# Last-head schedule of the normaliser broadcasts in both attention phases

A Trainium2 kernel in raw Bass for eight cores, reviewed for correctness before it was run.

## The reference

~~~python
import numpy as np
import jax
import jax.numpy as jnp
def _softmax(x, axis=-1):
    return jax.nn.softmax(x, axis=axis)
def _gelu(x):
    return jax.nn.gelu(x, approximate=True)
def _silu(x):
    return jax.nn.silu(x)
def _sigmoid(x):
    return jax.nn.sigmoid(x)
def _layernorm(x, axis=-1, eps=1e-5):
    m = jnp.mean(x, axis=axis, keepdims=True)
    v = jnp.var(x, axis=axis, keepdims=True)
    return (x - m) / jnp.sqrt(v + eps)
def _scatter_add(tgt, idx, src, axis=0):
    return tgt.at[idx].add(src)
def _segment_sum(src, seg, n):
    return jax.ops.segment_sum(src, seg, n)
kernel_name = 'mk_seq_postln_d1_jaxref_2048_37e4fd'
def setup_inputs(seed: int = 0):
    np.random.seed(seed)
    _w = jnp.asarray
    def _L0_attn_setup():
        import jax, jax.numpy as jnp
        import numpy as np
        D_MODEL = 2048
        HEADS = 16
        HEAD_DIM = D_MODEL // HEADS
        key = jax.random.key(seed)
        k1, k2, k3 = jax.random.split(key, 3)
        B, S = (1, 2048)
        x = jax.random.normal(k1, (B, S, D_MODEL), dtype=jnp.float32)
        Wqkv_w = jax.random.normal(k2, (D_MODEL + 2 * HEAD_DIM, D_MODEL), dtype=jnp.float32) * D_MODEL ** (-0.5)
        Wqkv_b = jnp.zeros((D_MODEL + 2 * HEAD_DIM,), dtype=jnp.float32)
        out_w = jax.random.normal(k3, (D_MODEL, D_MODEL), dtype=jnp.float32) * D_MODEL ** (-0.5)
        out_b = jnp.zeros((D_MODEL,), dtype=jnp.float32)
        return {'x': x, 'Wqkv_w': Wqkv_w, 'Wqkv_b': Wqkv_b, 'out_w': out_w, 'out_b': out_b}
    _L0_attn_in = _L0_attn_setup()
    def _L0_ffn_setup():
        import jax, jax.numpy as jnp
        import numpy as np
        N_HEAD = 16
        N_EMBD = 2048
        R = 8
        HEAD_DIM = N_EMBD // N_HEAD
        D_STD = HEAD_DIM - R
        THRESHOLD = 0.1
        B, T = (4, 1024)
        key = jax.random.key(seed)
        k1, k2, k3, k4, k5 = jax.random.split(key, 5)
        fused_dim = 2 * N_HEAD * D_STD + N_EMBD + 2 * N_HEAD * R
        x = jax.random.normal(k1, (B, T, N_EMBD), dtype=jnp.float32)
        Wa = jax.random.normal(k2, (N_EMBD, fused_dim), dtype=jnp.float32) * 0.02
        Wp = jax.random.normal(k3, (N_EMBD, N_EMBD), dtype=jnp.float32) * 0.02
        w_std = jax.random.uniform(k4, (N_HEAD,), dtype=jnp.float32, minval=0.3, maxval=0.7)
        w_rec = jax.random.uniform(k5, (N_HEAD,), dtype=jnp.float32)
        return {'x': x, 'Wa': Wa, 'Wp': Wp, 'w_std': w_std, 'w_rec': w_rec}
    _L0_ffn_in = _L0_ffn_setup()
    _d = {
        "L0_attn_x": _L0_attn_in["x"],
        "L0_attn_Wqkv_w": _L0_attn_in["Wqkv_w"],
        "L0_attn_Wqkv_b": _L0_attn_in["Wqkv_b"],
        "L0_attn_out_w": _L0_attn_in["out_w"],
        "L0_attn_out_b": _L0_attn_in["out_b"],
        "L0_ffn_Wa": _L0_ffn_in["Wa"],
        "L0_ffn_Wp": _L0_ffn_in["Wp"],
        "L0_ffn_w_std": _L0_ffn_in["w_std"],
        "L0_ffn_w_rec": _L0_ffn_in["w_rec"],
    }
    _x0 = _d["L0_attn_x"]
    _d["L0_attn_x"] = jax.random.normal(jax.random.fold_in(jax.random.key(seed), 1), (8, 2048, 2048), dtype=_x0.dtype)
    del _x0
    return _d
def reference(L0_attn_x, L0_attn_Wqkv_w, L0_attn_Wqkv_b, L0_attn_out_w, L0_attn_out_b, L0_ffn_Wa, L0_ffn_Wp, L0_ffn_w_std, L0_ffn_w_rec):
    def _L0_attn_ref(x, Wqkv_w, Wqkv_b, out_w, out_b):
        import jax, jax.numpy as jnp
        import numpy as np
        D_MODEL = 2048
        HEADS = 16
        HEAD_DIM = D_MODEL // HEADS
        B, S, _ = x.shape
        qkv = jnp.einsum('bsd,ed->bse', x, Wqkv_w) + Wqkv_b
        q = qkv[..., :D_MODEL]
        k = qkv[..., D_MODEL:D_MODEL + HEAD_DIM]
        v = qkv[..., D_MODEL + HEAD_DIM:]
        q = q.reshape(B, S, HEADS, HEAD_DIM)
        scale = 1.0 / np.sqrt(HEAD_DIM)
        scores = jnp.einsum('bqhd,bkd->bhqk', q, k) * scale
        min_val = jnp.finfo(scores.dtype).min
        causal = jnp.tril(jnp.ones((S, S), dtype=bool))
        scores = jnp.where(causal[None, None], scores, min_val)
        attn = jax.nn.softmax(scores, axis=-1)
        ctx = jnp.einsum('bhqk,bkd->bqhd', attn, v)
        ctx = ctx.reshape(B, S, D_MODEL)
        out = jnp.einsum('bsd,ed->bse', ctx, out_w) + out_b
        return out
    def _L0_ffn_ref(x, Wa, Wp, w_std, w_rec):
        import jax, jax.numpy as jnp
        import numpy as np
        N_HEAD = 16
        N_EMBD = 2048
        R = 8
        HEAD_DIM = N_EMBD // N_HEAD
        D_STD = HEAD_DIM - R
        THRESHOLD = 0.1
        B, T = (4, 1024)
        Bx, Tx, C = x.shape
        H, D, Ds, r = (N_HEAD, HEAD_DIM, D_STD, R)
        s_std = jnp.sqrt(jnp.clip(w_std, 1e-08, None))
        s_rec = jnp.sqrt(jnp.clip(w_rec, 1e-08, None))
        col_scale = jnp.concatenate([jnp.repeat(s_std, Ds), jnp.repeat(s_std, Ds), jnp.ones((C,), dtype=x.dtype), jnp.repeat(s_rec, r), jnp.repeat(s_rec, r)])
        Wb = Wa * col_scale[None, :]
        fused = x @ Wb
        q_std_end = H * Ds
        k_std_end = q_std_end + H * Ds
        v_end = k_std_end + C
        q_low_end = v_end + H * r
        def heads(t, d):
            return t.reshape(Bx, Tx, H, d).transpose(0, 2, 1, 3)
        Q_std = heads(fused[..., :q_std_end], Ds)
        K_std = heads(fused[..., q_std_end:k_std_end], Ds)
        V = heads(fused[..., k_std_end:v_end], D)
        Q_low = heads(fused[..., v_end:q_low_end], r)
        K_low = heads(fused[..., q_low_end:], r)
        use_ra = (w_rec > THRESHOLD)[None, :, None, None]
        q_tail = jnp.where(use_ra, K_low, Q_low)
        k_tail = jnp.where(use_ra, Q_low, K_low)
        Qf = jnp.concatenate([Q_std, q_tail], axis=-1)
        Kf = jnp.concatenate([K_std, k_tail], axis=-1)
        scale = 1.0 / jnp.sqrt(jnp.asarray(D, dtype=x.dtype))
        scores = jnp.einsum('bhtd,bhsd->bhts', Qf, Kf) * scale
        causal = jnp.tril(jnp.ones((Tx, Tx), dtype=bool))
        scores = jnp.where(causal[None, None], scores, jnp.finfo(scores.dtype).min)
        attn = jax.nn.softmax(scores, axis=-1)
        out = jnp.einsum('bhts,bhsd->bhtd', attn, V)
        y = out.transpose(0, 2, 1, 3).reshape(Bx, Tx, C)
        return y @ Wp
    x = L0_attn_x
    x = _layernorm(x + _L0_attn_ref(x, L0_attn_Wqkv_w, L0_attn_Wqkv_b, L0_attn_out_w, L0_attn_out_b), axis=-1)
    x = _layernorm(x + _L0_ffn_ref(x, L0_ffn_Wa, L0_ffn_Wp, L0_ffn_w_std, L0_ffn_w_rec), axis=-1)
    return x
~~~

## The kernel before

This version failed with a data race:

~~~text
RaceCondition: Single-core race (core 0)
WRITE(rb1_1_98) without proper synchronization with prior op WRITE(rb1_1_98) that updates a1bc1 to 240, but this WRITE only waited on a1bc1 >= 224. Both are SDMA packets (numbered per (queue, engine) ring, over the whole run, in the order their producers registered them): prior is packets on HWDGE queue of SP (qSPDynamicHW) engines 0,1,2,3,4,5,6,7,8,9,10,11,12,13,14,15 (#77 on engine 0); current is packets on HWDGE queue of SP (qSPDynamicHW) engines 0,1,2,3,4,5,6,7,8,9,10,11,12,13,14,15 (#79 on engine 0): same ring (engine 0), but no packet from #77 up to (not including) #79 carries DMB or WB, [cut]
Prior Instruction I-19933 :  SP DMACopy out=[dt.float32@rb1_1_98_set:[[512, 128], [1, 512]]] in=[dt.float32@rr_res_set+29184:[[0, 128], [1, 512]]] queue=qSPDynamicHW mode=Copy oob_is_err=True cce_op=AluOpType.bypass single_packet=False ant_dge_precooked=True  update:S[a1bc1]+=16
Current Instruction I-19936 :  SP DMACopy out=[dt.float32@rb1_1_98_set:[[512, 128], [1, 512]]] in=[dt.float32@rr_res_set+30208:[[0, 128], [1, 512]]] queue=qSPDynamicHW mode=Copy oob_is_err=True cce_op=AluOpType.bypass single_packet=False ant_dge_precooked=True  update:S[a1bc3]+=16
~~~

Parts that the change does not touch are left out, as marked.

~~~python
import math
import contextlib
from collections import deque
import numpy as np
import concourse.bass as bass
import concourse.mybir as mybir
from concourse.bass_utils import run_bass_kernel_spmd
F32 = mybir.dt.float32
BF16 = mybir.dt.bfloat16
AF = mybir.ActivationFunctionType
ALU = mybir.AluOpType
AX = mybir.AxisListType
S = 2048
D = 2048
H = 16
NCH = D // 128
NJ = S // 128
NW = S // 512
ISQ = 1.0 / math.sqrt(128.0)
EPS = 1e-5
ENGINES = ("tensor", "vector", "scalar", "gpsimd", "sync")
CONST0 = 16928
# ... lines 23 to 27 left out
class Prog:
# ... lines 29 to 37 left out
    def do(self, eng, fn, waits=(), inc=None, inc_by=1):
        flat = []
        for t in waits:
            if t is None:
                continue
            if isinstance(t, list):
                flat.extend(x for x in t if x is not None)
            else:
                flat.append(t)
        tokv = None
# ... lines 48 to 53 left out
    def pe(self, fn, waits=(), inc=True):
        return self.do("tensor", fn, waits=waits, inc="mm" if inc else None)
    def ve(self, fn, waits=()):
        return self.do("vector", fn, waits=waits, inc="ve")
# ... lines 58 to 65 left out
    def emit(self):
        nc = self.nc
        with contextlib.ExitStack() as es:
            handles = {n: es.enter_context(nc.semaphore(n)) for n in self.counts}
# ... lines 70 to 93 left out
STEPS = head_steps()
NST = len(STEPS)
WIN_END = [max(i for i, s in enumerate(STEPS) if s[0] == w) for w in range(NW)]
WIN_BEG = [min(i for i, s in enumerate(STEPS) if s[0] == w) for w in range(NW)]
# ... lines 98 to 103 left out
def build_program():
    nc = bass.Bass("TRN2", target_bir_lowering=False)
    x_d = nc.dram_tensor("x", [S, D], F32, kind="ExternalInput")
    xT_d = nc.dram_tensor("xT", [NW, 128, NCH, 512], F32, kind="ExternalInput")
    wq_d = nc.dram_tensor("wq", [18, 128, NCH * 128], F32, kind="ExternalInput")
    bqk_d = nc.dram_tensor("bqk", [128, 18], F32, kind="ExternalInput")
    bv_d = nc.dram_tensor("bv", [128, 128], F32, kind="ExternalInput")
    wo_d = nc.dram_tensor("wo", [4, H, 128, 512], F32, kind="ExternalInput")
    bo_d = nc.dram_tensor("bo", [128, D], F32, kind="ExternalInput")
    wqk_d = nc.dram_tensor("wqk", [H, 2, 128, NCH * 128], F32, kind="ExternalInput")
    wv_d = nc.dram_tensor("wv", [H // 2, 128, NCH * 256], F32, kind="ExternalInput")
    wp_d = nc.dram_tensor("wp", [4, H, 128, 512], F32, kind="ExternalInput")
    csel_d = nc.dram_tensor("csel", [128, H], F32, kind="ExternalInput")
    wrec_d = nc.dram_tensor("wrecb", [128, H], F32, kind="ExternalInput")
    out_d = nc.dram_tensor("out", [S, D], F32, kind="ExternalOutput")
    x2_d = nc.dram_tensor("x2_res", [S, D], F32, kind="Internal")
    rr_d = nc.dram_tensor("rr_res", [2 * H, NW, 512], F32, kind="Internal")
    P = Prog(nc)
# ... lines 122 to 124 left out
    def const(name, shape, dt):
        size = 4 if dt == F32 else 2
        for n in shape[1:]:
            size *= n
# ... lines 129 to 176 left out
    q2 = [row("q2_0", 4096, S, BF16), row("q2_1", 24576, S, BF16)]
    v2 = [row(f"v2_{i}", 8192 + 4096 * i, S, BF16) for i in range(3)]
    pt2 = [row(f"pt2_{i}", 28672 + 2048 * i, 1024, BF16) for i in range(4)]
    acc2 = row("acc2", 36864, 1024, F32)
    hi2 = row("hi2", 40960, 512, BF16)
    lo2 = row("lo2", 41984, 512, BF16)
    cf2 = [row(f"cf2_{i}", 43008 + 2048 * i, 512, F32) for i in range(5)]
    rb2 = [row("rb2", 53248, 512, F32)]
    r42 = row("r42", 55296, 512, F32)
    root = contextlib.ExitStack()
    def ps(name, cols):
        return root.enter_context(nc.psum_tensor(name, [128, cols], F32))
    s_ps = [ps("s_ps0", 1024), ps("s_ps1", 1024)]
    pj = [ps("pj0", 512), ps("pj1", 512)]
    c_ps = ps("c_ps", 512)
    l_ps = ps("l_ps", 512)
    banks = [pj[0][:, :], pj[1][:, :], s_ps[0][:, 0:512], s_ps[0][:, 512:1024],
             s_ps[1][:, 0:512], s_ps[1][:, 512:1024], c_ps[:, :], l_ps[:, :]]
    bank_free = [None] * 8
    pj_free = [None, None]
    pj_turn = [0]
    def next_pj():
        b = pj_turn[0] % 2
        pj_turn[0] += 1
        return b
    tok_small = [P.dma("sync", "ini0", bqk[:, :], bqk_d[:, :]),
                 P.dma("sync", "ini1", bv[:, :], bv_d[:, :])]
    tok_cs = P.dma("sync", "ini2", csel[:, :], csel_d[:, :])
    tok_wr = P.dma("sync", "ini3", wrecb[:, :], wrec_d[:, :])
    xT3 = bufB[:, :].rearrange("p (c s) -> p c s", c=NCH)
    tok_x = {}
    def load_x(w, parts):
        n = NCH // parts
        for i in range(parts):
            t = P.dma("gpsimd", f"xt{w}_{i}", xT3[:, i * n:(i + 1) * n, w * 512:(w + 1) * 512],
                      xT_d[w, :, i * n:(i + 1) * n, :])
            for c in range(i * n, (i + 1) * n):
                tok_x[(w, c)] = t
    tok_wk = P.dma("gpsimd", "lwk", wk1[:, :], wq_d[16, :, :])
    load_x(0, 4)
    tok_wv = P.dma("gpsimd", "lwv", wv1[:, :], wq_d[17, :, :])
    ws_tok = [None] * 3
    ws_tok[0] = P.dma("gpsimd", "ws0", ws[0][:, :], wq_d[0, :, :])
    load_x(1, 2)
    load_x(2, 2)
    load_x(3, 2)
    for i in (1, 2):
        ws_tok[i] = P.dma("gpsimd", f"ws{i}", ws[i][:, :], wq_d[i, :, :])
    t0 = P.gp(lambda g: g.memset(identf[:, :], 0.0))
    tok_ident = P.gp(lambda g: g.affine_select(
        out=identf[:, :], in_=identf[:, :], pattern=[[-1, 128]], compare_op=ALU.not_equal,
        fill=1.0, base=0, channel_multiplier=1), waits=[t0])
    t0 = P.ve(lambda v: v.memset(strip[:, :], 0.0))
    tok_strip = P.ve(lambda v: v.memset(strip[:, 96:128], 1.0), waits=[t0])
    tok_bqs = P.ve(lambda v: v.tensor_scalar_mul(bqs[:, :], bqk[:, 0:H], ISQ), waits=tok_small)
    t0 = P.ve(lambda v: v.tensor_scalar_max(csel[:, :], csel[:, :], 1e-8), waits=[tok_cs])
    tok_m01 = P.ve(lambda v: v.tensor_single_scalar(m01[:, :], wrecb[:, :], 0.1, ALU.is_gt),
                   waits=[tok_wr])
    tok_ck = P.ac(lambda s: s.activation(colk[:, :], csel[:, :], AF.Sqrt), waits=[t0])
    tok_cq = P.ac(lambda s: s.mul(colq[:, :], colk[:, :], ISQ), waits=[tok_ck])
    def gen_proj(lhs, rhs, waits_of, evac, free_after=None):
        b = next_pj()
        tok = None
        for c in range(NCH):
            wt = waits_of(c)
            if c == 0:
                wt = wt + [pj_free[b]]
            tok = P.pe(lambda t, c=c, b=b: t.matmul(pj[b][:, :], lhs(c), rhs(c),
                                                    start=(c == 0), stop=(c == NCH - 1)),
                       waits=wt, inc=(c == NCH - 1))
            if c == NCH - 1:
                pj_free[b] = evac(pj[b], tok)
                if free_after is not None:
                    free_after(tok)
            yield 1.0
    def run(gen):
        for _ in gen:
            pass
    class Att:
        def __init__(self, tag, row0, kbuf, qbuf, vbuf, ctx, pt, acc, hi, lo, cf, rb, r4,
                     bc_at, norm_at, norm_at_last, rb_last, cf_last):
            self.tag, self.row0 = tag, row0
            self.bc_at, self.norm_at, self.norm_at_last = bc_at, norm_at, norm_at_last
            self.rb_last, self.cf_last = rb_last + [r4], cf_last
            self.rb_last_free, self.cf_last_free = [], []
            self.kbuf, self.qbuf, self.vbuf, self.ctx = kbuf, qbuf, vbuf, ctx
            self.pt, self.acc, self.hi, self.lo = pt, acc, hi, lo
            self.cf, self.rb, self.r4 = cf, rb, r4
            self.k_ok, self.q_ok, self.v_ok = {}, {}, {}
            self.s_done = {}
            self.pv_done = {}
            self.mb_ok, self.mh_ok = {}, {}
            self.s_tok = {}
            self.exp_tok = {}
            self.p_ok = {}
            self.pt_pe = [None] * 4
            self.pt_ve = [None] * 4
            self.c_free = None
            self.cf_ok = {}
            self.cf_free = [None] * len(cf)
            self.hl_src_read = None
            self.hl_free = None
            self.hi_ok = None
            self.lo_ok = None
            self.fold_ok = None
            self.l_tok = {}
            self.r_tok, self.ro_tok = {}, {}
            self.rb_ok = {}
            self.rb_free = [None] * len(rb)
            self.norm_tok = {}
            self.stream = None
            self.used = 0.0
            self.inserts = deque()
            self.guard = []
            self.ctx_guard = []
            self.first_pt = []
        def feed(self, target):
            while self.used < target:
                cost = next(self.stream, None) if self.stream is not None else None
                if cost is None:
                    self.stream = None
                    cost = target - self.used
                self.used += cost
                while self.inserts and self.inserts[0][0] <= self.used:
                    self.inserts.popleft()[1]()
        def insert(self, after, fn):
            self.inserts.append((self.used + after, fn))
            self.inserts = deque(sorted(self.inserts, key=lambda e: e[0]))
        def stats(self, h):
            b = pj_turn[0] % 2
            q, k = self.qbuf(h), self.kbuf(h)
            e = h % 2
            tm = P.pe(lambda t: t.matmul(pj[b][:, 0:S // 8], q[:, 0:S:16], k[:, 0:S:8],
                                         start=True, stop=True),
                      waits=[self.q_ok[(h, w)] for w in range(NW)] +
                            [self.k_ok[(h, w)] for w in range(NW)] + [pj_free[b]])
            self.mh_ok[h] = P.ve(lambda v: v.reduce_max(mhat[e][:, :], pj[b][:, 0:S // 8],
                                                        axis=AX.X), waits=[tm])
            pj_free[b] = self.mh_ok[h]
        def shift(self, h):
            if h in self.mb_ok:
                return
            b = pj_turn[0] % 2
            e = h % 2
            tm = P.pe(lambda t: t.matmul(pj[b][:, 0:128], mhat[e][:, :].broadcast_to([128, 128]),
                                         identf[:, :], start=True, stop=True),
                      waits=[self.mh_ok[h], tok_ident, pj_free[b]])
            self.mb_ok[h] = P.ve(lambda v: v.reduce_max(mbias[e][:, :], pj[b][:, 0:128],
                                                        axis=AX.X, negate=True),
                                 waits=[tm, self.exp_tok.get((h - 1) * NST - 1)])
            pj_free[b] = self.mb_ok[h]
        def scores(self, g):
            h, i = g // NST, g % NST
            w, kind, chunk = STEPS[i]
            if i == 0:
                self.shift(h)
            sp = s_ps[g % 2]
            q, k = self.qbuf(h), self.kbuf(h)
            pcs = pieces(w, kind, chunk)
            def mm(t):
                last = None
                for (c, q0, o, n) in pcs:
                    last = t.matmul(sp[:, o:o + n], k[:, c * 128:(c + 1) * 128],
                                    q[:, w * 512 + q0:w * 512 + q0 + n], start=True, stop=True)
                return last
            self.s_tok[g] = P.pe(mm, waits=[self.q_ok[(h, w)], self.k_ok[(h, chunk // 4)],
                                            self.exp_tok.get(g - 2)] +
                                 ([bank_free[2 + 2 * (g % 2)], bank_free[3 + 2 * (g % 2)]]
                                  if g < 2 else []))
            if i in WIN_END:
                self.s_done[(h, w)] = self.s_tok[g]
# ... lines 348 to 350 left out
            self.exp_tok[g] = P.ac(lambda s: s.activation(pt[:, 0:n], sp[:, 0:n], AF.Exp,
                                                          bias=mbias[h % 2][:, :]),
                                   waits=[self.s_tok[g], self.mb_ok[h], self.pt_pe[b],
                                          self.pt_ve[b]] + (self.first_pt if g < 4 else []))
            ok = self.exp_tok[g]
            if kind != "full":
# ... lines 357 to 363 left out
        def sums(self, g):
# ... lines 365 to 370 left out
            if w == 0:
                if kind == "a":
                    t1 = P.ve(lambda v: v.tensor_copy(acc[:, 512:1024], pt[:, 0:512]),
                              waits=[ok, self.hl_src_read, self.fold_ok])
                    t = P.ve(lambda v: v.tensor_add(acc[:, 640:1024], acc[:, 640:1024],
                                                    pt[:, 512:896]), waits=[t1])
                else:
                    t1 = P.ve(lambda v: v.tensor_add(acc[:, 768:1024], acc[:, 768:1024],
                                                     pt[:, 0:256]), waits=[ok, self.acc_ok])
# ... lines 380 to 384 left out
            elif i == first + 1:
                p0, b0 = self.first_tile
                if kind == "full":
                    t = P.ve(lambda v: v.tensor_add(acc[:, :], p0[:, :], pt[:, :]),
                             waits=[ok, self.p_ok[g - 1], self.hl_src_read])
                else:
                    raise AssertionError
                self.pt_ve[b0] = t
# ... lines 393 to 395 left out
            elif kind == "a":
                P.ve(lambda v: v.tensor_add(acc[:, 0:512], acc[:, 0:512], pt[:, 0:512]),
                     waits=[ok, self.acc_ok])
                t = P.ve(lambda v: v.tensor_add(acc[:, 640:1024], acc[:, 640:1024],
                                                pt[:, 512:896]))
            else:
                P.ve(lambda v: v.tensor_add(acc[:, 256:512], acc[:, 256:512], pt[:, 0:256]),
                     waits=[ok, self.acc_ok])
# ... lines 404 to 412 left out
        def split_hi(self, w):
            src = self.acc[:, 512:1024] if w == 0 else self.acc[:, 0:512]
            self.hi_ok = P.ac(lambda s: s.copy(self.hi[:, :], src),
                              waits=[self.fold_ok, self.hl_free])
        def split_lo(self, w):
            src = self.acc[:, 512:1024] if w == 0 else self.acc[:, 0:512]
            self.lo_ok = P.ve(lambda v: v.tensor_sub(self.lo[:, :], src, self.hi[:, :]),
                              waits=[self.hi_ok, self.fold_ok, self.hl_free])
            self.hl_src_read = self.lo_ok
        def lsum(self, h, w):
            band = strip[:, 96 - 32 * w:224 - 32 * w]
            end = NW - 1 if h < H - 1 else NW - 2
            def mm(t):
                t.matmul(l_ps[:, :], band, self.hi[:, :], start=(w == 0), stop=False)
                return t.matmul(l_ps[:, :], band, self.lo[:, :], start=False, stop=(w == end))
            self.l_tok[h] = P.pe(mm, waits=[self.hi_ok, self.lo_ok, tok_strip] +
                                 ([self.r_tok.get(h - 1), bank_free[7]] if w == 0 else []))
            self.hl_free = self.l_tok[h]
        def recip(self, h):
            n = 128 if h < H - 1 else 96
            self.r_tok[h] = P.ve(lambda v: v.reciprocal(self.r4[0:n, :], l_ps[0:n, :]),
                                 waits=[self.l_tok[h], self.ro_tok.get(h - 1)])
            self.ro_tok[h] = P.dma("sync", f"{self.tag}ro", rr_d[self.row0 + h, 0:n // 32, :],
                                   self.r4[0:n:32, :], waits=[self.r_tok[h]])
        def rbuf(self, h, w):
            if h == H - 1:
                return self.rb_last[w], None
            n = (h * NW + w) % len(self.rb)
            return self.rb[n], n
        def cbuf(self, h, w):
            if h == H - 1 and self.cf_last is not None:
                return self.cf_last[w], None
            n = (h * NW + w) % len(self.cf)
            return self.cf[n], n
        def bcast(self, h, w):
            rb, n = self.rbuf(h, w)
            free = self.rb_free[n] if n is not None else self.rb_last_free
            self.rb_ok[(h, w)] = P.dma("sync", f"{self.tag}bc{w}", rb[:, :],
                                       rr_d[self.row0 + h, w:w + 1, :].broadcast_to([128, 512]),
                                       waits=[self.ro_tok[h], free])
        def norm(self, h, w):
            rb, n = self.rbuf(h, w)
            cf, m = self.cbuf(h, w)
            t = P.ve(lambda v: v.tensor_mul(self.ctx[:, h * S + w * 512:h * S + (w + 1) * 512],
                                            cf[:, :], rb[:, :]),
                     waits=[self.rb_ok[(h, w)], self.cf_ok[(h, w)]] + self.ctx_guard)
            if n is not None:
                self.rb_free[n] = t
            if m is not None:
                self.cf_free[m] = t
            self.norm_tok[(h, w)] = t
        def tail(self):
            h, w = H - 1, NW - 1
            ones = strip[:, 96:97].broadcast_to([128, 128])
            def mm(t):
                t.matmul(l_ps[:, :], ones, self.hi[:, :], start=True, stop=False)
                return t.matmul(l_ps[:, :], ones, self.lo[:, :], start=False, stop=True)
            t = P.pe(mm, waits=[self.hi_ok, self.lo_ok, self.r_tok[h]])
            for i in range(NW - 1):
                self.norm(h, i)
            self.rb_ok[(h, w)] = P.ve(lambda v: v.reciprocal(self.r4[:, :], l_ps[:, :]),
                                      waits=[t, self.ro_tok[h]])
            self.norm(h, w)
        def values(self, g):
            h, i = g // NST, g % NST
            w, kind, chunk = STEPS[i]
            pt = self.pt[g % 4]
            pcs = pieces(w, kind, chunk)
            beg, end = i == WIN_BEG[w], i == WIN_END[w]
            def mm(t):
                last = None
                for n_, (c, q0, o, n) in enumerate(pcs):
                    last = t.matmul(c_ps[:, q0:q0 + n], self.vbuf(h)[:, c * 128:(c + 1) * 128],
                                    pt[:, o:o + n], start=(beg and n_ == 0),
                                    stop=(end and n_ == 1))
                return last
            t = P.pe(mm, waits=[self.p_ok[g], self.v_ok[(h, chunk)], self.v_ok[(h, chunk + 1)]] +
                     ([self.c_free, bank_free[6]] if beg else []))
            self.pt_pe[g % 4] = t
            self.pv_done[h] = t
            if end:
                cf, m = self.cbuf(h, w)
                self.c_free = P.ac(lambda s: s.copy(cf[:, :], c_ps[:, :]),
                                   waits=[t, self.cf_free[m] if m is not None else
                                          self.cf_last_free])
                self.cf_ok[(h, w)] = self.c_free
        L_AT = {4: 0, 6: 1, 12: 2}
        def side(self, g):
            h, i = g // NST, g % NST
            if i in WIN_END:
                self.split_lo(WIN_END.index(i))
            if h > 0:
                norm_at = self.norm_at if h < H - 1 else self.norm_at_last
                if i == 1:
                    self.recip(h - 1)
                if i in norm_at:
                    self.norm(h - 1, norm_at[i])
                if i in self.bc_at:
                    self.bcast(h - 1, self.bc_at[i])
            if h == H - 1:
                if i == 14:
                    self.recip(h)
                    for w in range(NW - 1):
                        self.bcast(h, w)
        def run(self, target):
            n = H * NST
            self.scores(0)
            for g in range(n):
                h, i = g // NST, g % NST
                if g + 1 < n:
                    self.scores(g + 1)
                if i in WIN_END:
                    self.split_hi(WIN_END.index(i))
                self.side(g)
                self.feed(target(h, i))
                self.values(g)
                if i in self.L_AT:
                    self.lsum(h, self.L_AT[i])
                if i == 0 and h > 0:
                    self.lsum(h - 1, 3)
    at1 = Att("a1", 0, lambda h: kT, lambda h: q1[h % 2], lambda h: v1, bufA, pt1, acc1, hi1,
              lo1, cf1, rb1, r41, {3: 0, 4: 1, 6: 2, 7: 3}, {6: 0, 7: 1, 9: 2, 10: 3},
              {6: 0, 8: 1, 10: 2, 12: 3},
              [row(f"rl1_{i}", 24576 + 2048 * i, 512, F32) for i in range(3)], None)
    def xt(c, w):
        return bufB[:, c * S + w * 512:c * S + (w + 1) * 512]
    def load_ws(n, src, tok_free):
        ws_tok[n % 3] = P.dma("gpsimd", f"ws{n % 3}", ws[n % 3][:, :], src, waits=[tok_free])
    def q1_group(h, w):
        wt = ws[h % 3]
        lw = ws_tok[h % 3]
        def evac(b, tok):
            at1.q_ok[(h, w)] = P.ac(lambda s: s.activation(
                q1[h % 2][:, w * 512:(w + 1) * 512], b[:, :], AF.Identity,
                bias=bqs[:, h:h + 1], scale=ISQ),
                waits=[tok, tok_bqs, at1.s_done.get((h - 2, w))])
            return at1.q_ok[(h, w)]
        def after(tok):
            if w == NW - 1 and h + 3 < H:
                load_ws(h + 3, wq_d[h + 3, :, :], tok)
            if w == NW - 1 and h == H - 1:
                at1.proj_end = tok
        return gen_proj(lambda c: wt[:, c * 128:(c + 1) * 128], lambda c: xt(c, w),
                        lambda c: [lw, tok_x[(w, c)]], evac, after)
    def k1_group(w):
        def evac(b, tok):
            t = P.ac(lambda s: s.activation(kT[:, w * 512:(w + 1) * 512], b[:, :], AF.Identity,
                                            bias=bqk[:, 16:17]), waits=[tok] + tok_small)
            for h in range(H):
                at1.k_ok[(h, w)] = t
            return t
        return gen_proj(lambda c: wk1[:, c * 128:(c + 1) * 128], lambda c: xt(c, w),
                        lambda c: [tok_wk, tok_x[(w, c)]], evac)
    def v1_group(w):
        b = next_pj()
        t = None
        for j in range(4):
            def mm(te, j=j):
                last = None
                for c in range(NCH):
                    s0 = c * S + w * 512 + j * 128
                    last = te.matmul(pj[b][:, j * 128:(j + 1) * 128], bufB[:, s0:s0 + 128],
                                     wv1[:, c * 128:(c + 1) * 128],
                                     start=(c == 0), stop=(c == NCH - 1))
                return last
            t = P.pe(mm, waits=[tok_wv, tok_x[(w, NCH - 1)], pj_free[b]])
        o = 4 * w * 128
        t = P.ve(lambda v: v.tensor_add(
            v1[:, o:o + 512].rearrange("p (j f) -> p j f", j=4),
            pj[b][:, :].rearrange("p (j f) -> p j f", j=4),
            bv[:, :].unsqueeze(1).broadcast_to([128, 4, 128])), waits=[t] + tok_small)
        for j in range(4):
            for h in range(H):
                at1.v_ok[(h, 4 * w + j)] = t
        pj_free[b] = t
    kv_end = [None]
    for w in range(NW):
        run(k1_group(w))
        v1_group(w)
        run(q1_group(0, w))
    kv_end[0] = P.tok("mm")
    at1.stats(0)
    run(q1_group(1, 0))
    at1.shift(0)
    run(q1_group(1, 1))
    at1.used = 32.0
    def stream1():
        for h in range(1, H):
            for w in range(2 if h == 1 else 0, NW):
                for u in q1_group(h, w):
                    yield u
                if w == NW - 1:
                    at1.insert(7.0, lambda h=h: at1.stats(h))
                    at1.insert(11.5, lambda h=h: at1.shift(h))
                    yield 0.0
    at1.stream = stream1()
    LEAD1 = 36.0
    def target1(h, i):
        return 64.0 * h + LEAD1 + 64.0 * (i + 1) / NST
    ztok = [None] * 4
    tok_bo = P.dma("sync", "bo", bo[:, :], bo_d[:, :], waits=[kv_end[0], at1.v_ok[(0, NJ - 1)]])
    at1.run(target1)
    def outproj(att, ctx, wbuf, w_tok, resid, first_z, zfree, bias_tok, finish):
# ... lines 616 to 668 left out
                                                      op1=ALU.subtract), waits=[a, q])
            a = P.ve(lambda v: v.reciprocal(lrec[e][:, :], lvar[e][:, :]), waits=[a])
            a = P.ac(lambda s: s.activation(linv[e][:, :], lrec[e][:, :], AF.Sqrt), waits=[a])
            a = P.ve(lambda v: v.tensor_scalar(z[:, :], z[:, :], lnm[e][:, :], linv[e][:, :],
                                               op0=ALU.add, op1=ALU.mult), waits=[a])
            state["zrel"][j % 4] = finish(j, z, a)
        for ew in range(4):
            bs = [next_bank() for _ in range(4)]
            if ew == 0:
                for j in range(4):
                    heads(bs[j], j, 0, range(H - 1),
                          [att.norm_tok[(H - 2, NW - 1)], w_tok[0], bank_free[bs[j]]], False)
                    if j == 0:
                        att.tail()
                        for jj in first_z:
                            load_z(jj, zfree + [att.norm_tok[(H - 1, NW - 2)]])
                        bank_free[7] = att.rb_ok[(H - 1, NW - 1)]
                        for jj in range(4):
                            add_bias(jj)
                ts = [heads(bs[j], j, 0, [H - 1], [att.norm_tok[(H - 1, NW - 1)]], True)
                      for j in range(4)]
                for j in range(4):
                    evict(bs[j], j, 0, ts[j])
            else:
                for j in range(4):
                    t = heads(bs[j], j, ew, range(H), [w_tok[ew], bank_free[bs[j]]], True)
                    evict(bs[j], j, ew, t)
                    if ew == 3:
                        state[("pe", j)] = t
        for j in range(4):
            state["pe"] = state[("pe", j)]
            layernorm(j)
            if j + 4 < NJ:
                load_z(j + 4, state["zrel"][j])
                add_bias(j + 4)
        for j in range(4, NJ):
            for ew in range(4):
                b = next_bank()
                t = heads(b, j, ew, range(H), [bank_free[b]], True)
                evict(b, j, ew, t)
                state["pe"] = t
            layernorm(j)
            if j + 4 < NJ:
                load_z(j + 4, state["zrel"][j % 4])
                add_bias(j + 4)
        return state["zrel"], state["pe"]
    zsum4 = [const(f"zs4_{i}", [128, 4], F32) for i in range(4)]
    zsq4 = [const(f"zq4_{i}", [128, 4], F32) for i in range(4)]
    wo_tok = [P.dma("gpsimd", f"big{ew}",
                    bufB[:, ew * H * 512:(ew + 1) * H * 512].rearrange("p (h e) -> p h e", h=H),
                    wo_d[ew, :, :, :].rearrange("h p e -> p h e"), waits=[at1.proj_end]) for ew in range(4)]
    load_ws(0, wqk_d[0, 0, :, :], at1.proj_end)
    load_ws(1, wqk_d[0, 1, :, :], at1.proj_end)
    load_ws(2, wqk_d[1, 0, :, :], at1.proj_end)
    n1 = H * NST
    for i in (0, 1):
        bank_free[i] = pj_free[i]
        bank_free[2 + i] = at1.exp_tok[n1 - 2]
        bank_free[4 + i] = at1.exp_tok[n1 - 1]
    bank_free[6] = at1.c_free
    x2t_ok = [None] * NJ
    st1 = {"bf": [None, None], "tp": [None, None]}
    def finish1(j, z, tok):
        jb = j % 2
        tok_store = P.dma("sync", f"st{j % 4}", x2_d[j * 128:(j + 1) * 128, :], z[:, :],
                          waits=[tok])
        tok_bf = P.ac(lambda s: s.copy(x2bf[jb][:, :], z[:, :]),
                      waits=[tok, st1["tp"][jb]])
        st1["tp"][jb] = P.dma(
            "sync", f"tp{jb}",
            bufA[:, :].rearrange("p (c s) -> p c s", c=NCH)[:, :, j * 128:(j + 1) * 128],
            x2bf[jb][:, :].rearrange("p (c f) -> p c f", c=NCH),
            waits=[tok_bf], transpose=True)
        x2t_ok[j] = st1["tp"][jb]
        return [tok_store, tok_bf]
    zrel1, c1_end = outproj(at1, bufA, bufB, wo_tok, x_d, range(4),
                            [at1.pv_done[H - 1], at1.acc_ok], tok_bo, finish1)
    tok_wv2 = [P.dma("gpsimd", "lwk", wv2[:, :], wv_d[0, :, :], waits=[P.tok("gp")])]
    at2 = Att("a2", H, lambda h: k2[h % 2], lambda h: q2[h % 2], lambda h: v2[h % 3], bufB, pt2,
              acc2, hi2, lo2, cf2, rb2, r42, {3: 0, 5: 1, 7: 2, 9: 3}, {5: 0, 7: 1, 9: 2, 11: 3},
              {6: 0, 8: 1, 10: 2, 12: 3},
              [row(f"rl2_{i}", 2048 * i, 512, F32) for i in range(3)],
              [row(f"cl2_{i}", 12288 + 2048 * i, 512, F32) for i in range(4)])
    at2.ctx_guard = [c1_end]
    at2.first_pt = zrel1[0] + zrel1[1] + zrel1[2] + zrel1[3]
    pj_free[0], pj_free[1] = bank_free[0], bank_free[1]
    def slot(h, which):
        return (2 * h + which) % 3
    blend_ok = {}
    def blend(h):
        qt = ws[slot(h, 0)][:, :].rearrange("p (c e) -> p c e", c=NCH)[:, :, 120:128]
        kt = ws[slot(h, 1)][:, :].rearrange("p (c e) -> p c e", c=NCH)[:, :, 120:128]
        lt = ltmp[:, :].rearrange("p (c e) -> p c e", c=NCH)
        a = P.ve(lambda v: v.tensor_sub(lt, kt, qt),
                 waits=[ws_tok[slot(h, 0)], ws_tok[slot(h, 1)], tok_m01, blend_ok.get(h - 1)])
        a = P.ve(lambda v: v.tensor_scalar_mul(lt, lt, m01[:, h:h + 1]), waits=[a])
        P.ve(lambda v: v.tensor_add(qt, qt, lt), waits=[a])
        blend_ok[h] = P.ve(lambda v: v.tensor_sub(kt, kt, lt), waits=[a])
    def x2_waits(w):
        return [x2t_ok[4 * w + j] for j in range(4)]
    zguard = {("q", 0): zrel1[0], ("k", 0): zrel1[0], ("k", 1): zrel1[2], ("q", 1): zrel1[3]}
    vguard = [zrel1[1], zrel1[1] + zrel1[2], zrel1[2]]
    def qk2_group(h, w, kind):
        which = 0 if kind == "q" else 1
        wt = ws[slot(h, which)]
        buf = (q2 if kind == "q" else k2)[h % 2]
        col = (colq if kind == "q" else colk)
        def evac(b, tok):
            prev = at2.s_done.get((h - 2, w if kind == "q" else NW - 1))
            t = P.ac(lambda s: s.activation(buf[:, w * 512:(w + 1) * 512], b[:, :], AF.Copy,
                                            scale=col[:, h:h + 1]),
                     waits=[tok, tok_cq, prev] + zguard[(kind, h % 2)])
            (at2.q_ok if kind == "q" else at2.k_ok)[(h, w)] = t
            return t
        def after(tok):
            if w == NW - 1:
                n = 2 * h + which + 3
                if n < 2 * H:
                    load_ws(n, wqk_d[n // 2, n % 2, :, :], tok)
                    if n % 2 == 1:
                        at2.insert(42.0, lambda: blend(n // 2))
                if h == H - 1 and kind == "k":
                    at2.proj_end = tok
        return gen_proj(lambda c: wt[:, c * 128:(c + 1) * 128],
                        lambda c: bufA[:, c * S + w * 512:c * S + (w + 1) * 512],
                        lambda c: [blend_ok[h]] + x2_waits(w), evac, after)
    def v2_pair(g, t0):
        b = next_pj()
        tok = None
        for n in range(2 * NCH):
            tt, c = n // NCH, n % NCH
            s0 = c * S + (t0 + tt) * 128
            wt = [tok_wv2[0], x2t_ok[t0 + tt]] + ([pj_free[b]] if n == 0 else [])
            tok = P.pe(lambda t, tt=tt, c=c, s0=s0: t.matmul(
                pj[b][:, tt * 256:(tt + 1) * 256], bufA[:, s0:s0 + 128],
                wv2[:, c * 256:(c + 1) * 256], start=(c == 0), stop=(c == NCH - 1)),
                waits=wt, inc=(n == 2 * NCH - 1))
            if n == 2 * NCH - 1:
                for i in range(2):
                    h = 2 * g + i
                    src = pj[b][:, :].rearrange("p (t f) -> p t f", t=2)[:, :, i * 128:(i + 1) * 128]
                    dst = v2[h % 3][:, t0 * 128:(t0 + 2) * 128].rearrange("p (t f) -> p t f", t=2)
                    te = P.ve(lambda v, src=src, dst=dst: v.tensor_copy(dst, src),
                              waits=[tok, at2.pv_done.get(h - 3)] + vguard[h % 3])
                    at2.v_ok[(h, t0)] = te
                    at2.v_ok[(h, t0 + 1)] = te
                pj_free[b] = te
                if t0 == NJ - 2 and g + 1 < H // 2:
                    tok_wv2[0] = P.dma("gpsimd", "lwk", wv2[:, :], wv_d[g + 1, :, :], waits=[tok])
            yield 0.5
    blend(0)
    for w in range(3):
        run(qk2_group(0, w, "q"))
    for w in range(3):
        run(qk2_group(0, w, "k"))
    for t in range(0, 12, 2):
        run(v2_pair(0, t))
    run(qk2_group(0, 3, "q"))
    run(qk2_group(0, 3, "k"))
    at2.inserts.clear()
    at2.stats(0)
# ... lines 830 to 846 left out
    def begin2(h):
        return 384.0 * (h // 2) + (128.0 if h % 2 else 0.0)
    def lead2(h):
        return 36.0 if h % 2 else 0.0
    def target2(h, i):
        a = begin2(h) + lead2(h)
# ... lines 853 to 876 left out
_NC_CACHE = None
def kernel(L0_attn_x, L0_attn_Wqkv_w, L0_attn_Wqkv_b, L0_attn_out_w, L0_attn_out_b,
           L0_ffn_Wa, L0_ffn_Wp, L0_ffn_w_std, L0_ffn_w_rec):
    global _NC_CACHE
    if _NC_CACHE is None:
        _NC_CACHE = build_program()
# ... lines 883 to 932 left out
~~~

## The change

In the last head the normalising multiplies run at later steps than in the other heads, and the broadcasts of the reciprocal row sums have to follow them. Each `Att` now takes a `bc_at_last` table beside `norm_at_last`. `side` uses it for the last head, so a broadcast into a reused `rb` buffer is emitted only after the multiply that frees that buffer. Both phases get their own table, matched to two `rb` buffers in the first and one in the second.

~~~diff
--- before.py
+++ after.py
@@ -253,11 +253,13 @@
         for _ in gen:
             pass
     class Att:
         def __init__(self, tag, row0, kbuf, qbuf, vbuf, ctx, pt, acc, hi, lo, cf, rb, r4,
-                     bc_at, norm_at, norm_at_last, rb_last, cf_last):
+                     bc_at, norm_at, bc_at_last, norm_at_last, rb_last,
+                     cf_last):
             self.tag, self.row0 = tag, row0
             self.bc_at, self.norm_at, self.norm_at_last = bc_at, norm_at, norm_at_last
+            self.bc_at_last = bc_at_last
             self.rb_last, self.cf_last = rb_last + [r4], cf_last
             self.rb_last_free, self.cf_last_free = [], []
             self.kbuf, self.qbuf, self.vbuf, self.ctx = kbuf, qbuf, vbuf, ctx
             self.pt, self.acc, self.hi, self.lo = pt, acc, hi, lo
@@ -502,14 +504,15 @@
             if i in WIN_END:
                 self.split_lo(WIN_END.index(i))
             if h > 0:
                 norm_at = self.norm_at if h < H - 1 else self.norm_at_last
+                bc_at = self.bc_at if h < H - 1 else self.bc_at_last
                 if i == 1:
                     self.recip(h - 1)
                 if i in norm_at:
                     self.norm(h - 1, norm_at[i])
-                if i in self.bc_at:
-                    self.bcast(h - 1, self.bc_at[i])
+                if i in bc_at:
+                    self.bcast(h - 1, bc_at[i])
             if h == H - 1:
                 if i == 14:
                     self.recip(h)
                     for w in range(NW - 1):
@@ -531,9 +534,9 @@
                 if i == 0 and h > 0:
                     self.lsum(h - 1, 3)
     at1 = Att("a1", 0, lambda h: kT, lambda h: q1[h % 2], lambda h: v1, bufA, pt1, acc1, hi1,
               lo1, cf1, rb1, r41, {3: 0, 4: 1, 6: 2, 7: 3}, {6: 0, 7: 1, 9: 2, 10: 3},
-              {6: 0, 8: 1, 10: 2, 12: 3},
+              {3: 0, 4: 1, 7: 2, 9: 3}, {6: 0, 8: 1, 10: 2, 12: 3},
               [row(f"rl1_{i}", 24576 + 2048 * i, 512, F32) for i in range(3)], None)
     def xt(c, w):
         return bufB[:, c * S + w * 512:c * S + (w + 1) * 512]
     def load_ws(n, src, tok_free):
@@ -745,9 +748,9 @@
                             [at1.pv_done[H - 1], at1.acc_ok], tok_bo, finish1)
     tok_wv2 = [P.dma("gpsimd", "lwk", wv2[:, :], wv_d[0, :, :], waits=[P.tok("gp")])]
     at2 = Att("a2", H, lambda h: k2[h % 2], lambda h: q2[h % 2], lambda h: v2[h % 3], bufB, pt2,
               acc2, hi2, lo2, cf2, rb2, r42, {3: 0, 5: 1, 7: 2, 9: 3}, {5: 0, 7: 1, 9: 2, 11: 3},
-              {6: 0, 8: 1, 10: 2, 12: 3},
+              {3: 0, 6: 1, 8: 2, 10: 3}, {6: 0, 8: 1, 10: 2, 12: 3},
               [row(f"rl2_{i}", 2048 * i, 512, F32) for i in range(3)],
               [row(f"cl2_{i}", 12288 + 2048 * i, 512, F32) for i in range(4)])
     at2.ctx_guard = [c1_end]
     at2.first_pt = zrel1[0] + zrel1[1] + zrel1[2] + zrel1[3]
~~~

## The check

The check is the build for the chip, then a run in the instruction-level simulator with its race detector on. The run must end, and the outputs must be finite and agree with the reference within bounds. The ways it can end:

A. it passes
B. a data race: two accesses to the same memory (SBUF, PSUM or DRAM) that nothing orders, a PSUM bank conflict among them
C. a semaphore race: a wait that different increments can meet, or an increment or clear that is not ordered with a wait and can change what the wait sees
D. deadlock or hang: instructions wait on each other for ever, whether the build finds the cycle, the simulator stops, or the run times out
E. NaN or inf turns up in an output or on the way
F. wrong values: finite, but they differ from the reference by more than the check allows
G. a read of memory that was never written or still holds another tile's data, or an access out of bounds
H. the build refuses the kernel: no space, an operand or instruction that the hardware rules do not allow, or a check of the builder such as low-precision accumulation
I. the chip stops the program with an error

## The review, before the run

**Broadcast buffers, phase 1.** The old report has bc1 and bc3 meeting on `rb1_1`, so `rbuf` cycles over two buffers. `side` calls `norm` before `bcast` within a step. In the last head, bc0 is at step 3 and bc1 at step 4, after norms (13,2) and (13,3) of the previous head. Norm0 is at 6 and bc2 at 7 (buffer 0), norm1 at 8 and bc3 at 9 (buffer 1), norm2 at 10, norm3 at 12. Each `rb_free[n]` is therefore the right token when it is read. The reported race is closed.

**Broadcast buffers, phase 2.** There is one buffer. Bc0 is at 3; norm0 then bc1 at 6; norm1 then bc2 at 8; norm2 then bc3 at 10; norm3 at 12. Safe. The ordinary heads keep their old tables, which also interleave correctly.

**Arguments.** Both constructor calls pass the new dictionary in the position of `bc_at_last`. All four windows appear, and each comes before its norm.

**Semaphore counts.** Each `bc{w}` semaphore gets 16 per head, except that `bc3` gets none for head 15. Its next DMA follows a norm that waited for the previous one. For head 15 the chain is `ro_tok[15]`, then `recip(15)` at step 14, which comes after norm (14,3) on the same engine. No two DMAs share a semaphore in flight.

**Deadlock.** Every wait names a token emitted earlier, so emission order is a valid execution order.

**`l_ps` and `r4`.** The last head accumulates windows 0 to 2 and stops at `NW - 2`. `recip` reads 96 rows, and `tail` restarts the bank after `r_tok[h]`. The second `reciprocal` into `r4` waits for `ro_tok[h]`. Safe.

**`cf` slots.** In phase 2, `cf2` has five slots. Window 1 of head 15 ends near step 5, before norm (14,0) at step 6, so `cf_last` supplies separate rows. `cl2_*` lie over `v2_1` and `v2_2`, which heads 13 and 14 used. The copy waits for a head-15 PE token, which follows those reads.

**`rl2_*`.** They cover bytes 0 to 6144, over head 14's q and apparently its k. The DMA reaches them through `ro_tok[15]`, behind a head-15 PE result. Safe.

**Residual tiles against the last head's rows.** This is the place of least trust, and the run that failed in phase 1 may never have reached it. `zguard` and `vguard` imply four 8192-byte z tiles laid end to end. Tile 2 guards `k2_1` and `v2_2`, so it spans about 16384 to 24576. `cl2_3` is `12288 + 2048 * 3` = 18432 to 20480, inside tile 2.

In `outproj`, `att.tail()` emits norms 0 to 2, the reciprocal, then norm (15,3), which reads `cl2_3`. The z loads that follow use `load_z(jj, zfree + [att.norm_tok[(H - 1, NW - 2)]])`. That token covers norms 0 to 2 only. `zfree` is built before `tail` runs, so it cannot contain norm (15,3).

The load of z tile 2 may therefore start while norm (15,3) still waits for the tail matmul, which sits on PE behind the first tile's fifteen head matmuls. That is a DMA write over an unread `cl2_3`, with nothing ordering the two.

Phase 1 appears to escape: `cf_last` is None there, so window 3 uses `cf1`, and `rl1_*` are read by norms 0 to 2 alone. The second `outproj` call and the z declarations are not shown. A different z placement or `first_z` in phase 2 would remove the hazard.

**Numerics, shapes, dtypes.** Only emission order changes, so the formulas are untouched.

Chances: A 33%, B 56%, C 2%, D 1%, E 1%, F 3%, G 2%, H 1%, I 1%.

Forecast: B

## The result

The version failed with a data race.

~~~text
RaceCondition: Single-core race (core 0)
WRITE(z2_102) without proper synchronization with prior op WRITE(cl2_3_146) which is Activation instruction #1190, but this WRITE is only synchronized with Activation instructions through #1189. The current op is SDMA packets on HWDGE queue of SP (qSPDynamicHW) engines 0,1,2,3,4,5,6,7,8,9,10,11,12,13,14,15 (#213 on engine 0).
Prior Instruction I-18886 : ACT TensorCopy out=[dt.float32@cl2_3_146_set:[[512, 128], [1, 512]]] in=[dt.float32@c_ps_set:[[512, 128], [1, 512]]]  update:S[ac]++1
Current Instruction I-20200 :  SP DMACopy out=[dt.float32@z2_102_set:[[2048, 128], [1, 2048]]] in=[dt.float32@x2_res_set+524288:[[2048, 128], [1, 2048]]] queue=qSPDynamicHW mode=Copy oob_is_err=True cce_op=AluOpType.bypass single_packet=False ant_dge_precooked=True  update:S[zl2]+=16
~~~

## The repair

A later version passed the same check. Against the failing version:

~~~diff
--- before.py
+++ after.py
@@ -436,19 +436,19 @@
                                  waits=[self.l_tok[h], self.ro_tok.get(h - 1)])
             self.ro_tok[h] = P.dma("sync", f"{self.tag}ro", rr_d[self.row0 + h, 0:n // 32, :],
                                    self.r4[0:n:32, :], waits=[self.r_tok[h]])
         def rbuf(self, h, w):
             if h == H - 1:
                 return self.rb_last[w], None
             n = (h * NW + w) % len(self.rb)
             return self.rb[n], n
         def cbuf(self, h, w):
-            if h == H - 1 and self.cf_last is not None:
+            if h == H - 1 and self.cf_last[w] is not None:
                 return self.cf_last[w], None
             n = (h * NW + w) % len(self.cf)
             return self.cf[n], n
         def bcast(self, h, w):
             rb, n = self.rbuf(h, w)
             free = self.rb_free[n] if n is not None else self.rb_last_free
             self.rb_ok[(h, w)] = P.dma("sync", f"{self.tag}bc{w}", rb[:, :],
                                        rr_d[self.row0 + h, w:w + 1, :].broadcast_to([128, 512]),
                                        waits=[self.ro_tok[h], free])
@@ -530,19 +530,19 @@
                 self.feed(target(h, i))
                 self.values(g)
                 if i in self.L_AT:
                     self.lsum(h, self.L_AT[i])
                 if i == 0 and h > 0:
                     self.lsum(h - 1, 3)
     at1 = Att("a1", 0, lambda h: kT, lambda h: q1[h % 2], lambda h: v1, bufA, pt1, acc1, hi1,
               lo1, cf1, rb1, r41, {3: 0, 4: 1, 6: 2, 7: 3}, {6: 0, 7: 1, 9: 2, 10: 3},
               {3: 0, 4: 1, 7: 2, 9: 3}, {6: 0, 8: 1, 10: 2, 12: 3},
-              [row(f"rl1_{i}", 24576 + 2048 * i, 512, F32) for i in range(3)], None)
+              [row(f"rl1_{i}", 24576 + 2048 * i, 512, F32) for i in range(3)], [None] * NW)
     def xt(c, w):
         return bufB[:, c * S + w * 512:c * S + (w + 1) * 512]
     def load_ws(n, src, tok_free):
         ws_tok[n % 3] = P.dma("gpsimd", f"ws{n % 3}", ws[n % 3][:, :], src, waits=[tok_free])
     def q1_group(h, w):
         wt = ws[h % 3]
         lw = ws_tok[h % 3]
         def evac(b, tok):
             at1.q_ok[(h, w)] = P.ac(lambda s: s.activation(
@@ -745,19 +745,19 @@
         x2t_ok[j] = st1["tp"][jb]
         return [tok_store, tok_bf]
     zrel1, c1_end = outproj(at1, bufA, bufB, wo_tok, x_d, range(4),
                             [at1.pv_done[H - 1], at1.acc_ok], tok_bo, finish1)
     tok_wv2 = [P.dma("gpsimd", "lwk", wv2[:, :], wv_d[0, :, :], waits=[P.tok("gp")])]
     at2 = Att("a2", H, lambda h: k2[h % 2], lambda h: q2[h % 2], lambda h: v2[h % 3], bufB, pt2,
               acc2, hi2, lo2, cf2, rb2, r42, {3: 0, 5: 1, 7: 2, 9: 3}, {5: 0, 7: 1, 9: 2, 11: 3},
               {3: 0, 6: 1, 8: 2, 10: 3}, {6: 0, 8: 1, 10: 2, 12: 3},
               [row(f"rl2_{i}", 2048 * i, 512, F32) for i in range(3)],
-              [row(f"cl2_{i}", 12288 + 2048 * i, 512, F32) for i in range(4)])
+              [None, row("cl2", 12288, 512, F32), None, None])
     at2.ctx_guard = [c1_end]
     at2.first_pt = zrel1[0] + zrel1[1] + zrel1[2] + zrel1[3]
     pj_free[0], pj_free[1] = bank_free[0], bank_free[1]
     def slot(h, which):
         return (2 * h + which) % 3
     blend_ok = {}
     def blend(h):
         qt = ws[slot(h, 0)][:, :].rearrange("p (c e) -> p c e", c=NCH)[:, :, 120:128]
         kt = ws[slot(h, 1)][:, :].rearrange("p (c e) -> p c e", c=NCH)[:, :, 120:128]
~~~

## Which parts matter

Each of these was run through the same check:

- the repair without its part at lines 754 to 754 (from `[row(f"cl2_{i}", 12288 + 2048 * i, 512, F32) for i in range(4)])`) of the failing version: failed with a data race, as before

## Why

The fault is a reuse of SBUF rows between the last head of phase 2 and the residual tiles of the output projection that follows. The changed step tables do not cause it. The lines that do stand in both versions.

**The overlap.** The failing version gives the last head four private context rows, `row(f"cl2_{i}", 12288 + 2048 * i, 512, F32) for i in range(4)`. Row 3 covers 18432 to 20480. The declaration of `z2` is left out, but the message itself proves that it overlaps `cl2_3`. The source offset identifies the load: 524288 = 2 * 128 * 2048, so it is row tile 2 of `x2_res`.

**The missing order.**
1. `values` of the last step emits the final matmuls, then the ScalarE copy `s.copy(cf[:, :], c_ps[:, :])`. `cbuf` returns `self.cf_last[w]` for the last head, so window 3 lands in `cl2_3`. This is the prior instruction of the message, ACT #1190.
2. `tail` emits norms 0 to 2, a reciprocal, then `self.norm(h, w)` for window 3, the only reader of `cl2_3`.
3. `outproj` then emits `load_z(jj, zfree + [att.norm_tok[(H - 1, NW - 2)]])`. That token is norm (15,2). It implies the VectorE work before it, including `split_lo` of window 3, which waits for `split_hi` on ScalarE. It does not imply the later ScalarE copy of window 3.

The message says the load is ordered through #1189 and not #1190. By code order #1189 fits `split_hi` of window 3, if `feed` adds no ScalarE work between the two. The phase 2 call of `outproj`, and so its `zfree`, is left out. The message shows that whatever it holds does not reach the copy. In the phase 1 call `zfree` holds `pv_done[H - 1]`, the matmul token on which the copy itself waits, which would not reach it either.

**The repair.** The part that removes the race is `[None, row("cl2", 12288, 512, F32), None, None]`. The repair without it failed with the race as before.

With it, window 3 uses the ordinary ring: (15 * 4 + 3) % 5 = 3, which is `cf2_3` at 49152 to 51200. Slot 3 was last used by window 2 of head 14 (58 % 5 = 3), and norm (14,2) frees it at step 10. Windows 0 and 2 take slots 0 and 2. Window 1 keeps a private row because its slot 1 last held window 0 of head 14, which is freed only by the norm at step 6. By the review's estimate window 1 ends near step 5. The remaining row is read by norm (15,1), which precedes norm (15,2) on VectorE, so the existing wait covers it.

This is a cure: the copy and its read no longer share bytes with the load. No wait is added.

**The other parts.** `self.cf_last[w] is not None` lets single windows fall back to the ring, and `[None] * NW` keeps phase 1 valid under that test. They support the new list and change no placement by themselves. The run that kept them without the new list still failed.

The change under review did its own work. The old report on `rb1_1` is gone, and this run stopped on a phase 2 load instead.

Waiting for norm (15,3) before the z loads would also order the pair, at the cost of a later load; not run. The evidence does not show the exact bounds of `z2`.

## On a chip

It could do harm: the engines run in parallel and only semaphores order them (the Trainium skill, "Trainium Architecture — The Big Picture"), and the code puts none between this load and the window 3 copy or its read. If the load lands first, the copy spoils the residual tile; if it lands between the copy and norm (15,3), residual values enter the context. No chip run is shown, so how often this would happen is unknown.

## The review in hindsight

The review was right in letter and in cause. The step that decided it was comparing the last reader of `cl2_3` with the token the load waits on: "That token covers norms 0 to 2 only." It also placed row 3 by arithmetic, `12288 + 2048 * 3`, and inferred the z tiles from `zguard` and `vguard`, though their declaration is left out. It judged that phase 1 escapes because its window 3 used `cf1`, and the run reported nothing there.

One detail was left unworked. It described a "DMA write over an unread `cl2_3`", that is, the load against the VectorE read. The tool reported the load against the ScalarE copy that fills the row. Following `self.c_free` in `values` would have raised the question of this write too: the copy waits on the last matmul token, and, as the message shows, nothing on the load's side waits on the copy. A wait of the load for norm (15,3) would order both accesses.

## What to carry to other kernels

When scratch rows for a last iteration lie over memory that the next phase loads into, compare each row's last writer and last reader with the exact token the load waits on. A token for the next-to-last step does not by itself show that the last one has finished. A change that clears one reported race also lets the run go further, so check the phases after it, including lines that the change does not touch. Moving the late row out of the overlap can cure such a race without a new wait, provided that its new place is shown to be free by then.
